# A change to a kernel

A Trainium2 kernel in raw Bass. Each change is traced through the code before it is run; then its result is given, and at the end why.

## The inputs

From the reference program:

~~~python
kernel_name = 'mk_seq_postln_d1_jaxref_r8_83b021'
~~~

The reference program's inputs, by name, type and shape:

~~~text
L0_attn_embeddings: float32 [8, 512, 128]
L0_attn_W_Q: float32 [128, 128]
L0_attn_W_K: float32 [128, 128]
L0_attn_W_V: float32 [128, 128]
L0_ffn_gate_w: float32 [128, 8]
L0_ffn_gate_b: float32 [8]
L0_ffn_w1: float32 [8, 128, 512]
L0_ffn_b1: float32 [8, 512]
L0_ffn_w2: float32 [8, 512, 128]
L0_ffn_b2: float32 [8, 128]
L0_ffn_ln_g: float32 [128]
L0_ffn_ln_b: float32 [128]
~~~

## The kernel

This version passes the check below. Parts that the changes do not touch are left out, as marked.

~~~python
from contextlib import ExitStack
import concourse.bass as bass
from concourse import mybir
F32 = mybir.dt.float32
F16 = mybir.dt.float16
BF16 = mybir.dt.bfloat16
I32 = mybir.dt.int32
U32 = mybir.dt.uint32
U8 = mybir.dt.uint8
ALU = mybir.AluOpType
ACT = mybir.ActivationFunctionType
AX = mybir.AxisListType
P = 128
FIRST = 4
UNROLL = 8
LAG = 4
W1_LAG = 3
AHEAD = 3
W1_AHEAD = 2
TEMPERATURE = 0.9
EPS = 1e-5
BSCALE = 64.0
MASKED = -1e30
RSQRT_MAGIC = float(0x5F3759DF)
def moe_block(nc, emb, W_Q, W_K, W_V, gate_w, gate_b, w1, b1, w2, b2, ln_g, ln_b, out):
    B, S, D = emb.shape
    E, _, F = w1.shape
    TB = S // P
    NT = B * TB
    N = NT * P
    FC = F // P
    TOPK = 2
    SCALE = float(D) ** -0.5
    assert D == P and TB == 4 and E == 8
    PARTS = (4, 6, 7, 8)
    NP = len(PARTS)
    REGION = N + P
    SLOTS = REGION * E + (E - 1) * P
    J = N * TOPK // P + E - 1
    FULL = FIRST * TB * TOPK - (E - 1)
    WHOLE = [b * TB * TOPK + E - 1 for b in PARTS]
    REST = J - FULL
    BODIES = -(-J // UNROLL)
    LAST = J - (BODIES - 1) * UNROLL
    BOUND = FULL // UNROLL
    PADS_IN = BOUND - 1
    BLOCKS = 2 * E - 1
    ROW = D + 2
    GATE, BACK = D, D + 1
    slots = nc.dram_tensor("slots", [SLOTS, ROW], F32, kind="Internal").ap()
    returned = nc.dram_tensor("returned", [TOPK * N + BLOCKS * P, D], F32, kind="Internal").ap()
    ctx = ExitStack()
    with ctx:
        def sb(name, shape, dt=F32):
            return ctx.enter_context(nc.sbuf_tensor(name, shape, dt))
        def sem(name):
            return ctx.enter_context(nc.semaphore(name))
# ... lines 58 to 60 left out
        before = sb("before", [P, P], F16)
# ... lines 62 to 75 left out
        OFF = [P * i * (i + 1) // 2 for i in range(TB + 1)]
# ... lines 77 to 124 left out
        LO = 32
# ... lines 126 to 130 left out
        RING = 4
# ... lines 132 to 136 left out
        h = sb("h", [P, RING, F])
        Y_RING = 16
        y = x[:, 0:Y_RING, :]
        EARLY = 4 * TB
        pair = sb("pair", [P, TOPK, NT, D])
        sum_stats = sb("sum_stats", [P, NT, 6])
        sum_moments = sb("sum_moments", [P, NT, 2])
        sum_var, sum_tmp = sb("sum_var", [P, NT]), sb("sum_tmp", [P, NT])
        sum_rstd, sum_shift = sb("sum_rstd", [P, NT]), sb("sum_shift", [P, NT])
        bank = [ctx.enter_context(nc.psum_tensor(f"bank{i}", [P, 512], F32)) for i in range(8)]
        A0, A1, S01, S2, S3, T0, T1, O = bank
        score = [S01[:, 0:P], S01[:, P:3 * P], S2[:, 0:3 * P], S3[:, 0:4 * P]]
        ps_of_step = (O, A0, T0, T1)
        psH_first, psH = (S2, S3, S01, S2, S3, S01, S2, S3), (S01, S2, S3, A1)
        def psT(s):
            return ps_of_step[(s - AHEAD) % 4][:, 0:P]
        def psY(s):
            return ps_of_step[(s + LAG) % 4][:, P:P + D]
        prefix_psum = A1[:, P:P + (TB + 1) * E]
        const_ready = sem("const_ready")
        ones_ready = sem("ones_ready")
        w_loaded = sem("w_loaded")
        gate_loaded, b1_loaded = sem("gate_loaded"), sem("b1_loaded")
        small_loaded = sem("small_loaded")
        x_loaded = [sem(f"x_loaded{b}") for b in range(B)]
        ew_loaded = sem("ew_loaded")
        wT_psum, wT_ready = sem("wT_psum"), sem("wT_ready")
        m_psum, m_ready = sem("m_psum"), sem("m_ready")
        xT_psum, xT_ready = sem("xT_psum"), sem("xT_ready")
        g_psum, g_ready = sem("g_psum"), sem("g_ready")
        v_psum, v_ready = sem("v_psum"), sem("v_ready")
        scores_psum, negmax_ready = sem("scores_psum"), sem("negmax_ready")
        probs_ready = sem("probs_ready")
        pT_psum, pT_ready = sem("pT_psum"), sem("pT_ready")
        attn_psum, attn_read = sem("attn_psum"), sem("attn_read")
        xn_ready, xnT_psum, xnT_ready = sem("xn_ready"), sem("xnT_psum"), sem("xnT_ready")
        rstd_ready, rows_copied = sem("rstd_ready"), [sem(f"rows_copied{b}") for b in range(B)]
        logits_psum, logits_read = sem("logits_psum"), sem("logits_read")
        gap_ready, egap_ready = sem("gap_ready"), sem("egap_ready")
        both_ready = sem("both_ready")
        route_psum, route_read = sem("route_psum"), sem("route_read")
        dispatch_ready, numbers_ready = sem("dispatch_ready"), sem("numbers_ready")
        pads_known = sem("pads_known")
        dispatched = [sem(f"dispatched{g}") for g in range(2)]
        padded_out = sem("padded_out")
        emptied = sem("emptied")
        bias_loaded, bias_ready = sem("bias_loaded"), sem("bias_ready")
        b1_psum, b1_ready = sem("b1_psum"), sem("b1_ready")
        slot_loaded = [sem(f"slot_loaded{s}") for s in range(UNROLL)]
        slot_read = sem("slot_read")
        wait_held = sem("wait_held")
        w1_ready = sem("w1_ready")
        w1_loaded = [sem(f"w1_loaded{s}") for s in range(UNROLL)]
        first_psum, step_done = sem("first_psum"), sem("step_done")
        slotT_ready, h_ready, y_ready = sem("slotT_ready"), sem("h_ready"), sem("y_ready")
        y_returned = [sem(f"y_returned{s}") for s in range(Y_RING)]
        pair_loaded = [sem(f"pair_loaded{b}") for b in range(B)]
        normed, res_ready = sem("normed"), sem("res_ready")
        aggregated, rooted, scaled = sem("aggregated"), sem("rooted"), sem("scaled")
        late_ready = {b: sem(f"late_ready{b}") for b in (4, 5, 6, 7)}
        stored = sem("stored")
        NCONST, FIRST_CONST = 13 + B, 4
        UNITS = 3
        UNIT = [(0, 1), (2,), (3,)]
        block = ctx.enter_context(nc.Block())
        def xn(t):
            return rows[:, 0, t, 0:D]
        def returns_to(end):
            return [16 * len(range(s, end, Y_RING)) for s in range(Y_RING)]
        LOAD_AT = {b: WHOLE[0] + 15 + b for b in range(4)} | {b: WHOLE[1] + 10 + b for b in (4, 5)}
        LN_B_AT = WHOLE[0] - 3
        FINAL_AT, FINAL_SHARE = WHOLE[0] + 7, 6
        NORM_FROM, NORM_AT, OUT_AT, ROOT_AT = 2 * TB, 55, 67, (52, 65)
        LAST_ACT = TB // 2
        ROOTS = ((0, 4), (0, 6), (4, 6), (6, 7), (6, 7), (7, 8), (7, 8))
        def root_tiles(r):
            return slice(ROOTS[r][0] * TB, ROOTS[r][1] * TB)
        @block.sync
        def _(sp):
            emb_t = emb.rearrange("b (t p) d -> b p t d", p=P)
            def load_x(b):
                sp.dma_start(x[:, b * TB:(b + 1) * TB, :], emb_t[b]).then_inc(x_loaded[b], 16)
            def copy_rows(b):
                tiles = slice(b * TB, (b + 1) * TB)
                sp.wait_ge(xn_ready, b + 1)
                sp.dma_start(rows[:, 1, tiles, 0:D], rows[:, 0, tiles, 0:D]).then_inc(rows_copied[b], 16)
            def fill_pads(e, at):
                sp.dma_start(slots[bass.ds(at, P), :], empty[:, e, :]).then_inc(padded_out, 16)
            def pad_rows():
                sp.wait_ge(pads_known, 1)
                _, at = nc.values_load_multi_w_load_instructions(
                    pad_at[0:1, :], engines=[mybir.EngineType.SP], min_val=0, max_val=SLOTS - P,
                    skip_runtime_bounds_check_because="a region has room for a tile behind its last row")
                return at
            def tile_rows(first, n):
                _, at = nc.values_load_multi_w_load_instructions(
                    row_of[0:1, bass.ds(first, n)], engines=[mybir.EngineType.SP], min_val=0, max_val=SLOTS - P,
                    skip_runtime_bounds_check_because="table_link() computes a tile's first row")
                return at
            def tile_experts(first, n):
                _, e = nc.values_load_multi_w_load_instructions(
                    expert_of[0:1, bass.ds(LAG + first, n)], engines=[mybir.EngineType.SP], min_val=0, max_val=E - 1,
                    skip_runtime_bounds_check_because="table_link() computes 0 .. E - 1")
                return e
            def load_w1(j, e):
                sp.wait_ge(step_done, j - UNROLL + 1)
                sp.dma_start(w1_now[:, j % UNROLL, :], w1[bass.ds(e, 1)].rearrange("a p f -> (a p) f")).then_inc(w1_loaded[j % UNROLL], 16)
            def load_slots(s, at):
                sp.dma_start(slot_x[:, s, :], slots[bass.ds(at, P), :]).then_inc(slot_loaded[s], 16)
            def load_pair(b):
                for k in range(TOPK):
                    sp.dma_start(pair[:, k, b * TB:(b + 1) * TB, :],
                                 returned[k * N + b * S:k * N + (b + 1) * S, :].rearrange("(p t) d -> p t d", p=P)).then_inc(pair_loaded[b], 16)
            def wait_whole(n):
                for r, done in enumerate(returns_to(WHOLE[n])):
                    sp.wait_ge(y_returned[r], done)
            load_x(0)
            sp.dma_start(wq[:], W_Q).then_inc(w_loaded, 16)
            sp.dma_start(wk[:], W_K).then_inc(w_loaded, 16)
            sp.dma_start(wv[:], W_V).then_inc(w_loaded, 16)
            load_x(1)
            sp.dma_start(b1_rows[:], b1.rearrange("e (c p) -> (e c) p", p=P)).then_inc(b1_loaded, 16)
            sp.dma_start(gw[:], gate_w).then_inc(gate_loaded, 16)
            sp.dma_start(gb[:], gate_b.rearrange("(a e) -> a e", a=1).broadcast_to([P, E])).then_inc(gate_loaded, 16)
            load_x(2)
            for r in (0, LO):
                sp.dma_start(bias_f[r:r + E, :], b2).then_inc(bias_loaded, 16)
            for b in range(3, B):
                load_x(b)
            for row, src in ((lng, ln_g), (lnb, ln_b)):
                sp.dma_start(row[:], src.rearrange("(a e) -> a e", a=1).broadcast_to([P, D])).then_inc(small_loaded, 16)
            for e in range(E):
                sp.dma_start(w1_all[:, e, :], w1[e]).then_inc(ew_loaded, 16)
                sp.dma_start(w2_all[:, e * FC * D:(e + 1) * FC * D].rearrange("p (c d) -> p c d", c=FC),
                             w2[e].rearrange("(c p) d -> p c d", p=P)).then_inc(ew_loaded, 16)
            sp.wait_ge(const_ready, NCONST)
            sp.dma_start(slots[REGION * E:SLOTS, :].rearrange("(j p) w -> p j w", p=P), empty[:, E:BLOCKS, :]).then_inc(emptied, 16)
            for b in range(B - 2):
                copy_rows(b)
            sp.wait_ge(numbers_ready, 1)
            first_rows = tile_rows(0, UNROLL)
            sp.wait_ge(dispatched[0], 16 * TOPK * FIRST * TB)
            for s, at in enumerate(first_rows):
                if s == AHEAD + 1:
                    sp.wait_ge(pT_ready, (B - 1) * UNITS + 1)
                elif s == AHEAD + 2:
                    sp.wait_ge(pT_ready, B * UNITS)
                elif s == AHEAD + 3:
                    copy_rows(B - 2)
                load_slots(s, at)
            def body(i):
                tiles = LAST if isinstance(i, int) and i == BODIES - 1 else UNROLL
                at = tile_rows(i * UNROLL, tiles)
                late = isinstance(i, int) and i >= BOUND
                pads = pad_rows() if i == PADS_IN else []
                first_w1 = max(i * UNROLL - W1_LAG, BOUND * UNROLL) if late else 0
                experts = tile_experts(first_w1, i * UNROLL + tiles - W1_LAG - first_w1) if late else []
                for s in range(tiles):
                    j = i * UNROLL + s
                    sp.wait_ge(slot_read, j - (UNROLL - 1))
                    sp.sem_inc(wait_held, 1)
                    if isinstance(i, int) and j == FULL:
                        sp.wait_ge(dispatched[1], 16 * TOPK * (B - FIRST) * TB)
                        sp.wait_ge(padded_out, 16 * E)
                        sp.wait_ge(emptied, 16)
                    load_slots(s, at[s])
                    if i == PADS_IN:
                        fill_pads(s, pads[s])
                    if j == UNROLL + AHEAD - 1:
                        copy_rows(B - 1)
                    if late and j - W1_LAG >= BOUND * UNROLL:
                        load_w1(j - W1_LAG, experts[j - W1_LAG - first_w1])
                    for b, at_j in LOAD_AT.items():
                        if isinstance(i, int) and j == at_j:
                            if b in (0, FIRST):
                                wait_whole(0 if b < FIRST else 1)
                            load_pair(b)
            for i in range(1, BOUND):
                body(i)
            sp.wait_ge(numbers_ready, 2)
            for i in range(BOUND, BODIES):
                body(i)
            for k, e in enumerate(tile_experts(J - W1_LAG, W1_LAG)):
                load_w1(J - W1_LAG + k, e)
            wait_whole(2)
            load_pair(B - 2)
            wait_whole(3)
            load_pair(B - 1)
            out_p = out.rearrange("b (t p) d -> p (b t) d", p=P)
            sp.wait_ge(res_ready, EARLY // 2)
            sp.dma_start(out_p[:, 0:EARLY, :], pair[:, 1, 0:EARLY, :]).then_inc(stored, 16)
            for b, parts in ((4, 1), (5, 1), (6, 1), (7, 2)):
                sp.wait_ge(late_ready[b], parts)
                sp.dma_start(out_p[:, b * TB:(b + 1) * TB, :], pair[:, 1, b * TB:(b + 1) * TB, :]).then_inc(stored, 16)
            sp.wait_ge(stored, 16 * 5)
        @block.tensor
        def _(pe):
            def transpose_x(b):
                pe.wait_ge(x_loaded[b], 16)
                if b:
                    pe.wait_ge(v_ready, b)
                for t in range(TB):
                    m = nc.tensor.transpose(A0[:, t * P:(t + 1) * P], x[:, b * TB + t, :], ident[:])
                m.then_inc(xT_psum, 1)
            def project_g(b):
                pe.wait_ge(xT_ready, b + 1)
                nc.tensor.matmul(A0[:], mqk[:], xT[:], start=True, stop=True).then_inc(g_psum, 1)
            def project_v(b):
                pe.wait_ge(g_ready, b + 1)
                for t in range(TB):
                    m = nc.tensor.matmul(A0[:, t * P:(t + 1) * P], xT[:, t * P:(t + 1) * P], wv[:], start=True, stop=True)
                m.then_inc(v_psum, 1)
            def scores(b):
                pe.wait_ge(g_ready, b + 1)
                if b:
                    pe.wait_ge(probs_ready, b * UNITS)
                for u in range(UNITS):
                    for i in UNIT[u]:
                        nc.tensor.matmul(score[i], gT[:, i * P:(i + 1) * P], xT[:, 0:(i + 1) * P], start=True, stop=False)
                        m = nc.tensor.matmul(score[i][:, i * P:(i + 1) * P], ident_b[:], mask[:], start=False, stop=True)
                    m.then_inc(scores_psum, 1)
            def transpose_probs(b, u):
                bk = (T0, T1, T0)[u]
                pe.wait_ge(probs_ready, b * UNITS + (u + 1))
                if u == 2:
                    pe.wait_ge(pT_ready, b * UNITS + 1)
                elif u == 0 and b:
                    pe.wait_ge(pT_ready, b * UNITS)
                o0 = OFF[UNIT[u][0]]
                for i in UNIT[u]:
                    for j in range(i + 1):
                        o = OFF[i] + j * P
                        m = nc.tensor.transpose(bk[:, o - o0:o - o0 + P], probs[:, o:o + P], ident[:])
                m.then_inc(pT_psum, 1)
            def weigh_values(b, u):
                pe.wait_ge(pT_ready, b * UNITS + (u + 1))
                if u == 0:
                    pe.wait_ge(v_ready, b + 1)
                    if b:
                        pe.wait_ge(attn_read, b)
                for i in UNIT[u]:
                    for j in range(i + 1):
                        o = OFF[i] + j * P
                        m = nc.tensor.matmul(O[:, i * P:(i + 1) * P], probsT[:, o:o + P], v[:, j, :],
                                             start=(j == 0), stop=(j == i))
                if u == UNITS - 1:
                    m.then_inc(attn_psum, 1)
            def transpose_xn(b):
                pe.wait_ge(xn_ready, b + 1)
                if b:
                    pe.wait_ge(logits_read, b)
                    pe.wait_ge(route_read, b)
                else:
                    pe.wait_ge(b1_ready, 1)
                for t in range(TB):
                    m = nc.tensor.transpose(A1[:, t * P:(t + 1) * P], xn(b * TB + t), ident[:])
                m.then_inc(xnT_psum, 1)
            def gate(b):
                pe.wait_ge(xnT_ready, b + 1)
                if b == 0:
                    pe.wait_ge(gate_loaded, 32)
                for t in range(TB):
                    m = nc.tensor.matmul(A1[:, t * E:(t + 1) * E], xnT[:, t * P:(t + 1) * P], gw[:], start=True, stop=True)
                m.then_inc(logits_psum, 1)
            def prefix_sums(b):
                pe.wait_ge(both_ready, b + 1)
                where = prefix_psum
                nc.tensor.matmul(where, before[:], both[:, b % 2, :, :].rearrange("p t e -> p (t e)"), start=True, stop=False)
                for t in range(TB):
                    m = nc.tensor.matmul(where[:, (t + 1) * E:].rearrange("p (t e) -> p t e", e=E), ones_h[:],
                                         both[:, b % 2, t:t + 1, :].broadcast_to([P, TB - t, E]),
                                         start=False, stop=(t == TB - 1))
                m.then_inc(route_psum, 1)
            def transpose_slots(i, s):
                pe.wait_ge(slot_loaded[s], i * 16 + 16)
                if not isinstance(i, int) or i * UNROLL + s - AHEAD >= LAG + 4:
                    pe.wait_ge(y_ready, i * UNROLL + (s - AHEAD - LAG - 3))
                return nc.tensor.transpose(psT(s), slot_x[:, s, 0:D], ident[:])
# ... lines 415 to 462 left out
            def one_hot(e):
                return by_expert[:].bitcast(U8)[:, bass.ds(e[1], 2 * P)].bitcast(F16)
# ... lines 465 to 478 left out
            def contract(j, s, e):
                pe.wait_ge(h_ready, j + 1)
                if not isinstance(j, int) or j > 3:
                    pe.wait_ge(y_ready, j - 3)
                o = psY(s)
                nc.tensor.matmul(o, one_hot(e), bias[:], start=True, stop=False)
                for c in range(FC):
                    w2_c = w2_all[:].bitcast(U8)[:, 4 * c * D:][:, bass.ds(e[0], 4 * D)].bitcast(F32)
                    m = nc.tensor.matmul(o, h[:, s % RING, c * P:(c + 1) * P], w2_c, start=False, stop=(c == FC - 1))
                return m
            def expert_numbers(first, n):
                _, e = nc.values_load_multi_w_load_instructions(expert_of[0:1, bass.ds(first, n)],
                                                                engines=[mybir.EngineType.PE], min_val=0, max_val=E - 1,
                                                                skip_runtime_bounds_check_because="table_link() computes 0 .. E - 1")
                return [(pe.snap(k * (4 * FC * D)), pe.snap(k * (2 * P))) for k in e]
# ... lines 494 to 525 left out
        def _(act):
            def copy_g(b):
                act.wait_ge(g_psum, b + 1)
                nc.scalar.activation(gT[:], A0[:], ACT.Copy).then_inc(g_ready, 1)
            def copy_v(b):
                act.wait_ge(v_psum, b + 1)
                nc.scalar.activation(v[:].rearrange("p t d -> p (t d)"), A0[:], ACT.Copy).then_inc(v_ready, 1)
            def copy_xnT(b):
                act.wait_ge(xnT_psum, b + 1)
                nc.scalar.activation(xnT[:], A1[:], ACT.Copy).then_inc(xnT_ready, 1)
            def copy_probsT(b, u):
                act.wait_ge(pT_psum, b * UNITS + (u + 1))
                a, n = OFF[UNIT[u][0]], OFF[UNIT[u][-1] + 1] - OFF[UNIT[u][0]]
                nc.scalar.activation(probsT[:, a:a + n], (T0, T1, T0)[u][:, 0:n], ACT.Copy).then_inc(pT_ready, 1)
            def normalise_x(b):
                act.wait_ge(rstd_ready, b + 1)
                for t in range(TB):
                    m = nc.scalar.activation(xn(b * TB + t), z[:, t, :], ACT.Identity, bias=shift[:, t:t + 1], scale=rstd[:, t:t + 1])
                m.then_inc(xn_ready, 1)
            def exponentials(b):
                for u in range(UNITS):
                    act.wait_ge(negmax_ready, b * UNITS + (u + 1))
                    for i in UNIT[u]:
                        col = slice(b * TB + i, b * TB + i + 1)
                        m = nc.scalar.activation(probs[:, OFF[i]:OFF[i + 1]], score[i], ACT.Exp,
                                                 bias=negmax[:, col], accum_out=rowsum[:, col])
                    m.then_inc(probs_ready, 1)
            def copy_xT(b):
                act.wait_ge(xT_psum, b + 1)
                nc.scalar.activation(xT[:], A0[:], ACT.Copy).then_inc(xT_ready, 1)
            def gate_tanh(b):
                tiles = slice(b * TB, (b + 1) * TB)
                act.wait_ge(gap_ready, b + 1)
                nc.scalar.activation(egap[:, tiles], gap[:, tiles], ACT.Tanh, scale=0.5 / TEMPERATURE).then_inc(egap_ready, 1)
            def step(b):
# ... lines 561 to 577 left out
                if b < B - 1:
                    copy_v(b + 1)
            act.wait_ge(ones_ready, 1)
            nc.scalar.activation(egap[:, 0:1], ones[:, 0:1], ACT.Exp)
            act.wait_ge(wT_psum, 1)
            nc.scalar.activation(wqkT[:], A1[:, 0:2 * P], ACT.Copy).then_inc(wT_ready, 1)
            act.wait_ge(m_psum, 1)
            nc.scalar.activation(mqk[:], A1[:, 2 * P:3 * P], ACT.Copy, scale=SCALE).then_inc(m_ready, 1)
            copy_xT(0)
# ... lines 587 to 591 left out
            def expert_numbers(first, n):
                _, e = nc.values_load_multi_w_load_instructions(expert_of[0:1, bass.ds(first, n)],
                                                                engines=[mybir.EngineType.Activation], min_val=0, max_val=E - 1,
                                                                skip_runtime_bounds_check_because="table_link() computes 0 .. E - 1")
                return e
            def take_w1(s, e):
                nc.scalar.activation(w1_now[:, s % UNROLL, :], w1_all[:, bass.ds(e, 1), :].rearrange("p a f -> p (a f)"),
                                     ACT.Copy).then_inc(w1_ready, 1)
            def gelu(j, s, first):
                act.wait_ge(step_done, j + 1)
                bank_ = psH_first[s] if isinstance(j, int) and j < UNROLL else psH[s % 4]
                for c in range(FC):
                    cols = slice(c * P, (c + 1) * P)
                    m = nc.scalar.activation(h[:, s % RING, cols], bank_[:, cols], ACT.Gelu,
                                             bias=b1_cols[:, c:][:, bass.ds(first, 1)])
                m.then_inc(h_ready, 1)
            def scale_and_shift(k):
                return nc.scalar.activation(pair[:, 1, k, :], pair[:, 0, k, :], ACT.Identity,
                                            bias=sum_shift[:, k:k + 1], scale=sum_rstd[:, k:k + 1])
            def normalise(t, done):
                scale_and_shift(t)
                scale_and_shift(t + 1).then_inc(done, 1)
            def take_root(r):
                act.wait_ge(aggregated, r + 1)
                tiles = root_tiles(r)
                nc.scalar.activation(sum_var[:, tiles].rearrange("p (t a) -> p t a", a=1), sum_moments[:, tiles, 1:2],
                                     ACT.Sqrt, bias=eps[:]).then_inc(rooted, 1)
            def normalise_late(b, r, done, n=TB):
                act.wait_ge(scaled, r + 1)
                for k in range(b * TB, b * TB + n):
                    m = scale_and_shift(k)
                m.then_inc(done, 1)
            def body(i, first=False, last=False):
                tiles = LAST if last else UNROLL
                late = isinstance(i, int) and i >= BOUND
                n = tiles + W1_AHEAD if not isinstance(i, int) or i < BOUND - 1 else tiles
                e = expert_numbers(i * UNROLL + LAG, n)
                for s in range(tiles):
                    if not late and s + W1_AHEAD < n:
                        take_w1(s + W1_AHEAD, e[s + W1_AHEAD])
                    gelu(i * UNROLL + s, s, act.snap(e[s] * FC))
                    if first and s == 0:
                        normalise_x(B - 1)
                    if first and s == 2:
                        copy_xnT(B - 1)
                    if first and s == 4:
                        gate_tanh(B - 1)
                    if isinstance(i, int):
                        j = i * UNROLL + s
                        if j in ROOT_AT:
                            take_root(ROOT_AT.index(j))
                        if j in (NORM_AT, OUT_AT):
                            act.wait_ge(scaled, 1 if j == NORM_AT else 2)
                        t = NORM_FROM + 2 * (j - NORM_AT)
                        if NORM_FROM <= t < EARLY:
                            normalise(t, normed)
                        if j >= OUT_AT:
                            normalise(2 * (j - OUT_AT), res_ready)
            act.wait_ge(ew_loaded, 16 * 2 * E)
            act.wait_ge(b1_ready, 1)
            act.wait_ge(numbers_ready, 1)
            for s, e in enumerate(expert_numbers(LAG, W1_AHEAD)):
                take_w1(s, e)
            nc.scalar.activation(unused[:], ones[:, 0:1], ACT.Gelu)
            gate_tanh(B - 2)
            body(0, first=True)
            with act.Fori(1, BOUND - 1) as i:
                body(i)
            for i in range(BOUND - 1, BODIES):
                if i == BOUND:
                    act.wait_ge(numbers_ready, 2)
                body(i, last=(i == BODIES - 1))
            take_root(2)
            for t in range(2 * (J - OUT_AT), EARLY, 2):
                normalise(t, res_ready)
            take_root(3)
            normalise_late(4, 2, late_ready[4])
            normalise_late(5, 2, late_ready[5])
            take_root(4)
            take_root(5)
            normalise_late(6, 4, late_ready[6])
            take_root(6)
            normalise_late(7, 6, late_ready[7], LAST_ACT)
        @block.vector
        def _(dve):
            vec = nc.vector
            def maxima(b, u):
                dve.wait_ge(scores_psum, b * UNITS + (u + 1))
                for i in UNIT[u]:
                    m = vec.reduce_max(negmax[:, b * TB + i:b * TB + i + 1], score[i], AX.X, negate=True)
                m.then_inc(negmax_ready, 1)
            def residual(b):
                dve.wait_ge(attn_psum, b + 1)
                vec.reciprocal(rinv[:], rowsum[:, b * TB:(b + 1) * TB])
                dve.drain()
                if b:
                    dve.wait_ge(xn_ready, b)
                for t in range(TB):
                    m = vec.scalar_tensor_tensor(out=z[:, t, :], in0=O[:, t * P:(t + 1) * P], scalar=rinv[:, t:t + 1],
                                                 in1=x[:, b * TB + t, :], op0=ALU.mult, op1=ALU.add)
                m.then_inc(attn_read, 1)
            def rsqrt_step(i, r, variance, tmp):
                if i == 0:
                    vec.tensor_scalar(r.bitcast(I32), variance.bitcast(I32), -0.5, RSQRT_MAGIC, ALU.mult, ALU.add)
                elif i in (1, 5):
                    vec.tensor_tensor(tmp, r, r, ALU.mult)
                elif i == 2:
                    vec.tensor_tensor(tmp, tmp, variance, ALU.mult)
                elif i == 3:
                    vec.scalar_tensor_tensor(out=tmp, in0=tmp, scalar=-10.0 / 3.0, in1=tmp, op0=ALU.add, op1=ALU.mult)
                elif i == 4:
                    vec.scalar_tensor_tensor(out=r, in0=tmp, scalar=5.0, in1=r, op0=ALU.add, op1=ALU.mult)
                elif i == 6:
                    vec.scalar_tensor_tensor(out=tmp, in0=tmp, scalar=-0.5 * 0.375 ** 3, in1=variance, op0=ALU.mult, op1=ALU.mult)
                else:
                    vec.scalar_tensor_tensor(out=r, in0=tmp, scalar=1.5 * 0.375, in1=r, op0=ALU.add, op1=ALU.mult)
            def add_ln_b(b):
                x1 = rows[:, 0, b * TB:(b + 1) * TB, 0:D]
                vec.tensor_tensor(x1, x1, lnb[:].rearrange("p (a d) -> p a d", a=1).broadcast_to([P, TB, D]), ALU.add)
            def copy_slots(j, s):
                if isinstance(j, int) and j < AHEAD:
                    dve.wait_ge(first_psum, j + 1)
                else:
                    dve.wait_ge(step_done, j - (AHEAD - 1))
                vec.tensor_copy(slot_back[:, bass.ds(j, 1)], slot_x[:, s % UNROLL, BACK:ROW])
                vec.tensor_copy(slot_gate[:, j % (2 * UNROLL):j % (2 * UNROLL) + 1], slot_x[:, s % UNROLL, GATE:BACK]).then_inc(slot_read, 1)
                vec.tensor_copy(slot_xT[:, s % RING, :], psT(s)).then_inc(slotT_ready, 1)
            def norm_and_choose(b, norm=True, choose=True, route=None, table=False):
                c = b - 1
                ctiles, buf = slice(c * TB, (c + 1) * TB), c % 2
                if norm:
                    dve.wait_ge(attn_read, b + 1)
                    for t in range(TB):
                        vec.bn_stats(stats[:, t, :], z[:, t, :])
                if route is not None:
                    route_link(route, 0)
                if choose:
                    dve.wait_ge(logits_psum, b)
                    vec.tensor_tensor(logits[:], A1[:, 0:TB * E].rearrange("p (t e) -> p t e", t=TB),
                                      gb[:].rearrange("p (a e) -> p a e", a=1).broadcast_to([P, TB, E]), ALU.add).then_inc(logits_read, 1)
                dve.drain()
                if table:
                    first_table(0)
# ... lines 735 to 739 left out
                if choose:
                    for t in range(TB):
                        vec.max(top[:, t, :], logits[:, t, :])
                dve.drain()
                if table:
                    first_table(1)
# ... lines 746 to 749 left out
                if choose:
                    for t in range(TB):
                        vec.max_index(topi[:, t, :], top[:, t, :], logits[:, t, :])
                    vec.tensor_tensor(gap[:, ctiles].rearrange("p (t a) -> p t a", a=1), top[:, :, 1:2], top[:, :, 0:1],
                                      ALU.subtract).then_inc(gap_ready, 1)
                dve.drain()
                if table:
                    first_table(2)
# ... lines 758 to 766 left out
                if norm:
                    dve.drain()
                    rsqrt_step(1, rstd[:], var[:], square[:])
                if choose:
                    if not norm:
                        dve.drain()
                    vec.tensor_tensor(both[:, buf, 0:TB, :], chosen[:, buf, 0, :, :], chosen[:, buf, 1, :, :], ALU.add).then_inc(both_ready, 1)
                if norm:
                    for i in range(2, 8):
                        dve.drain()
                        if table:
                            first_table(i + 1)
                        rsqrt_step(i, rstd[:], var[:], square[:])
                    dve.drain()
                    vec.scalar_tensor_tensor(out=shift[:].rearrange("p (t a) -> p t a", a=1), in0=moments[:, :, 0:1], scalar=-1.0,
                                             in1=rstd[:].rearrange("p (t a) -> p t a", a=1), op0=ALU.mult, op1=ALU.mult).then_inc(rstd_ready, 1)
            ROUTE_LINKS = 4
# ... lines 784 to 805 left out
            ONE_EXPERT = 65536.0
            def tiles_by(n, m):
                return tile_start[:, 0:n].rearrange("p (t a) -> p t a", a=1).broadcast_to([1, n, m])
            def by_tiles(row, n, m):
                return row.rearrange("p (a e) -> p a e", a=1).broadcast_to([1, n, m])
            def split_found(first, n):
                vec.tensor_scalar(row_of[:, first:first + n], found[:, 0:n], 0xFFFF, None, ALU.bitwise_and)
                vec.tensor_scalar(expert_of[:, LAG + first:LAG + first + n], found[:, 0:n], 16, None,
                                  ALU.logical_shift_right).then_inc(numbers_ready, 1)
# ... lines 815 to 873 left out
            def step(b):
                for u in range(UNITS):
                    if b < B - 1:
                        maxima(b + 1, u)
                    if b > 2:
                        dve.drain()
                        route_link(b - 2, u)
                if b > 2:
                    dve.drain()
                    route_link(b - 2, UNITS)
                residual(b)
# ... lines 885 to 890 left out
            def split_biases():
                dve.wait_ge(bias_loaded, 32)
                low = slice(LO, LO + E)
                vec.tensor_scalar(bias_f[low, :], bias_f[low, :], BSCALE, None, ALU.mult).then_inc(bias_ready, 1)
                vec.tensor_scalar(bias[0:E, :], bias_f[0:E, :], BSCALE, None, ALU.mult).then_inc(bias_ready, 1)
                dve.wait_ge(bias_ready, 2)
                vec.tensor_copy(bias_t[low, :], bias_f[low, :]).then_inc(bias_ready, 1)
                dve.wait_ge(bias_ready, 3)
                vec.tensor_tensor(bias[low, :], bias_f[low, :], bias_t[low, :], ALU.subtract).then_inc(bias_ready, 2)
# ... lines 900 to 916 left out
            def weigh(i, s):
                dve.wait_ge(step_done, i * UNROLL + (s + LAG + 1))
                j = i * UNROLL + s
                if j >= Y_RING:
                    dve.wait_ge(y_returned[j % Y_RING], 16 * (j // Y_RING))
                vec.tensor_scalar(y[:, j % Y_RING, :], psY(s), slot_gate[:, j % (2 * UNROLL):j % (2 * UNROLL) + 1], None, ALU.mult).then_inc(y_ready, 1)
            one = "p (t a) -> p t a"
            def over(row, n):
                return row[:].rearrange("p (a d) -> p a d", a=1).broadcast_to([P, n, D])
            def minus_mean_times_rstd(tiles):
                return vec.scalar_tensor_tensor(out=sum_shift[:, tiles].rearrange(one, a=1), in0=sum_moments[:, tiles, 0:1],
                                                scalar=-1.0, in1=sum_rstd[:, tiles].rearrange(one, a=1),
                                                op0=ALU.mult, op1=ALU.mult)
            def add_pair(b):
                tiles = slice(b * TB, (b + 1) * TB)
                dve.wait_ge(pair_loaded[b], 16 * TOPK)
                vec.tensor_tensor(pair[:, 0, tiles, :], pair[:, 0, tiles, :], pair[:, 1, tiles, :], ALU.add)
            def take_stats(b):
                for t in range(b * TB, (b + 1) * TB):
                    vec.bn_stats(sum_stats[:, t, :], pair[:, 0, t, :])
            def aggregate(b):
                for t in range(b * TB, (b + 1) * TB):
                    m = vec.bn_aggr(sum_moments[:, t, :], sum_stats[:, t, :])
                return m
            def times_g(b):
                z_ = pair[:, 1, b * TB:(b + 1) * TB, :]
                vec.tensor_tensor(z_, z_, over(lng, TB), ALU.mult)
            def plus_x(b):
                tiles = slice(b * TB, (b + 1) * TB)
                vec.tensor_tensor(pair[:, 0, tiles, :], pair[:, 1, tiles, :], rows[:, 0, tiles, 0:D], ALU.add)
            def finish_root(r, shifted=True):
                tiles = root_tiles(r)
                dve.wait_ge(rooted, r + 1)
                m = vec.reciprocal(sum_rstd[:, tiles], sum_var[:, tiles])
                if shifted:
                    dve.drain()
                    m = minus_mean_times_rstd(tiles)
                m.then_inc(scaled, 1)
            def centre_times_g(b):
                for t in range(b * TB, (b + 1) * TB):
                    vec.scalar_tensor_tensor(out=pair[:, 1, t, :], in0=pair[:, 0, t, :], scalar=sum_moments[:, t, 0:1],
                                             in1=lng[:], op0=ALU.subtract, op1=ALU.mult)
            def times_rstd_plus_x(b):
                for t in range(b * TB, (b + 1) * TB):
                    vec.scalar_tensor_tensor(out=pair[:, 0, t, :], in0=pair[:, 1, t, :], scalar=sum_rstd[:, t:t + 1],
                                             in1=rows[:, 0, t, 0:D], op0=ALU.mult, op1=ALU.add)
            def scale_first(b):
                dve.wait_ge(normed, (b - 1) * TB // 2)
                times_g(b)
            HEAD = [("add", 3), ("stats", 4), ("aggregate", 2)]
            FUSED = [("centre", 5), ("rescale", 5), ("stats", 4), ("aggregate", 2)]
            PLAIN = [("scale", 3), ("plus", 3), ("stats", 4), ("aggregate", 2)]
            FINAL = [(what, b, cost) for b in range(4) for what, cost in HEAD]
            FINAL += [("centre", 0, 5), ("centre", 1, 5), ("root", 0, 3)]
            FINAL += [(what, b, cost) for b in (0, 1) for what, cost in FUSED[1:]]
            FINAL += [(what, b, cost) for b in (2, 3) for what, cost in PLAIN]
            FINAL += [(what, b, cost) for b in (4, 5) for what, cost in HEAD]
            FINAL += [("centre", 4, 5), ("centre", 5, 5), ("root", 1, 3)]
            FINAL += [(what, b, cost) for b in (4, 5) for what, cost in FUSED[1:]]
            def finished_by(j):
                share, n = FINAL_SHARE * (j - FINAL_AT), 0
                while n < len(FINAL) and sum(cost for _, _, cost in FINAL[:n + 1]) <= share:
                    n += 1
                return n
            def final_unit(q):
                what, b, _ = FINAL[q]
                again = (what, b) in [(w, c) for w, c, _ in FINAL[:q]]
                dve.drain()
                if what == "add":
                    add_pair(b)
                elif what == "stats":
                    take_stats(b)
                elif what == "aggregate":
                    m = aggregate(b)
                    if (b, again) in ((3, False), (5, False), (5, True)):
                        m.then_inc(aggregated, 1)
                elif what == "centre":
                    centre_times_g(b)
                elif what == "rescale":
                    times_rstd_plus_x(b)
                elif what == "scale":
                    scale_first(b)
                elif what == "plus":
                    plus_x(b)
                else:
                    finish_root(b)
            def take_moments(b):
                dve.drain()
                take_stats(b)
                dve.drain()
                aggregate(b).then_inc(aggregated, 1)
            def last_steps():
                for q in range(finished_by(J), len(FINAL)):
                    final_unit(q)
                add_pair(6)
                take_moments(6)
                finish_root(2)
                centre_times_g(6)
                finish_root(3)
                dve.drain()
                times_rstd_plus_x(6)
                take_moments(6)
                add_pair(7)
                take_moments(7)
                finish_root(4)
                centre_times_g(7)
                finish_root(5)
                dve.drain()
                times_rstd_plus_x(7)
                take_moments(7)
                finish_root(6)
                dve.drain()
                for t in range(7 * TB + LAST_ACT, 8 * TB):
                    m = vec.tensor_scalar(pair[:, 1, t, :], pair[:, 0, t, :], sum_rstd[:, t:t + 1], sum_shift[:, t:t + 1],
                                          ALU.mult, ALU.add)
                m.then_inc(late_ready[7], 1)
            def body(i, first=False, last=False):
                for s in range(LAST if last else UNROLL):
                    if not last or s + AHEAD < LAST:
                        copy_slots(i * UNROLL + s + AHEAD, s + AHEAD)
                    if s >= LAG:
                        weigh(i, s - LAG)
                    elif not first:
                        weigh(i - 1, s - LAG + UNROLL)
                    if first and s == 3:
                        norm_and_choose(B, norm=False)
                    if first and s in (6, 7):
                        for q in (2 * s - 12, 2 * s - 11):
                            dve.drain()
                            route_link(B - 1, q)
                    if isinstance(i, int) and i == 1:
                        for q in ((0, 1, 2, 3), (4, 5), (6, 7), (8,), (9,), (10, 11), (), ())[s]:
                            dve.drain()
                            rest_table(q)
                    j = i * UNROLL + s
                    if j == LN_B_AT:
                        dve.wait_ge(small_loaded, 32)
                        dve.wait_ge(dispatched[0], 16 * TOPK * FIRST * TB)
                        dve.wait_ge(dispatched[1], 16 * TOPK * (B - FIRST) * TB)
                    if LN_B_AT <= j < LN_B_AT + B:
                        add_ln_b(j - LN_B_AT)
                    if j >= FINAL_AT:
                        for q in range(finished_by(j), finished_by(j + 1)):
                            final_unit(q)
            for q in range(ROUTE_LINKS):
                dve.drain()
                route_link(B - 2, q)
            body(0, first=True)
            for i in range(1, BODIES):
                body(i, last=(i == BODIES - 1))
            for j in range(J - LAG, J):
                weigh(j // UNROLL, j % UNROLL)
            last_steps()
        @block.gpsimd
        def _(pool):
            made = sem("made")
            g_ = nc.gpsimd
            g_.memset(ident[:], 0.0).then_inc(made, 1)
            g_.memset(mask[:], 0.0).then_inc(made, 1)
            pool.wait_ge(made, 2)
            g_.affine_select(out=ident[:], in_=ident[:], compare_op=ALU.not_equal, fill=1.0, base=0,
                             pattern=[[-1, P]], channel_multiplier=1).then_inc(const_ready, 1)
            g_.affine_select(out=mask[:], in_=mask[:], compare_op=ALU.is_ge, fill=MASKED, base=0,
                             pattern=[[-1, P]], channel_multiplier=1).then_inc(const_ready, 1)
            g_.memset(before[:], 1.0).then_inc(const_ready, 1)
            pool.wait_ge(const_ready, 3)
            g_.tensor_copy(ident_b[:], ident[:]).then_inc(const_ready, 1)
            g_.affine_select(out=before[:], in_=before[:], compare_op=ALU.is_gt, fill=0.0, base=0,
                             pattern=[[1, P]], channel_multiplier=-1).then_inc(const_ready, 1)
            g_.memset(ones_h[:], 1.0).then_inc(const_ready, 1)
            small = dict(channel_multiplier=0, allow_small_or_imprecise_dtypes=True)
            g_.iota(expert_id[:], [[1, E]], base=0, **small).then_inc(const_ready, 1)
            g_.iota(tile_start[:], [[P, REST]], base=0, **small).then_inc(const_ready, 1)
            g_.iota(first_place[:], [[REGION, E]], base=0, **small).then_inc(const_ready, 1)
            for b in range(B):
                g_.iota(rows[:, :, b * TB:(b + 1) * TB, BACK], [[N, TOPK], [1, TB]], base=b * S, channel_multiplier=TB,
                        allow_small_or_imprecise_dtypes=True).then_inc(const_ready, 1)
            g_.memset(expert_of[:], 0).then_inc(const_ready, 1)
            g_.memset(bias[:], 0.0).then_inc(const_ready, 1)
            g_.memset(empty[:], 0.0).then_inc(made, 1)
            g_.memset(by_expert[:], 0.0).then_inc(made, 1)
            pool.wait_ge(made, 4)
            g_.iota(empty[:, :, BACK], [[P, BLOCKS]], base=TOPK * N, channel_multiplier=1,
                    allow_small_or_imprecise_dtypes=True).then_inc(const_ready, 1)
            hot = by_expert[:].rearrange("p (e m) -> p e m", e=E)
            g_.affine_select(out=hot, in_=hot, compare_op=ALU.not_equal, fill=1.0 / BSCALE, base=0,
                             pattern=[[-1, E], [0, P]], channel_multiplier=1).then_inc(made, 1)
            pool.wait_ge(made, 5)
            g_.affine_select(out=hot, in_=hot, compare_op=ALU.not_equal, fill=1.0 / BSCALE, base=-LO,
                             pattern=[[-1, E], [0, P]], channel_multiplier=1).then_inc(const_ready, 1)
            RETURNS_AHEAD = 3
            def dispatch(b, t):
                for k in range(TOPK):
                    c = k * TB + t
                    g_.indirect_dma_start(slots, bass.IndirectOffsetOnAxis(ap=slot_of[:, b, c:c + 1], axis=0),
                                          rows[:, k, b * TB + t, :], None).then_inc(dispatched[0 if b < FIRST else 1], 16)
            def give_back(j):
                pool.wait_ge(y_ready, j + 1)
                g_.indirect_dma_start(returned, bass.IndirectOffsetOnAxis(ap=slot_back[:, j:j + 1], axis=0),
                                      y[:, j % Y_RING, :], None).then_inc(y_returned[j % Y_RING], 16)
            for b in range(B):
                if b == B - 1:
                    for j in range(RETURNS_AHEAD):
                        give_back(j)
                pool.wait_ge(dispatch_ready, b + 1)
                pool.wait_ge(rows_copied[b], 16)
                for t in range(TB):
                    dispatch(b, t)
            for j in range(RETURNS_AHEAD, J):
                give_back(j)
_INS = ["L0_attn_embeddings", "L0_attn_W_Q", "L0_attn_W_K", "L0_attn_W_V", "L0_ffn_gate_w", "L0_ffn_gate_b",
        "L0_ffn_w1", "L0_ffn_b1", "L0_ffn_w2", "L0_ffn_b2", "L0_ffn_ln_g", "L0_ffn_ln_b"]
def kernel(**inputs):
# ... lines 1130 to 1135 left out
    for name in _INS:
        a = _np.ascontiguousarray(inputs[name])
        arrays[f"in_{name}_dram"] = a
        args.append(nc.dram_tensor(f"in_{name}_dram", a.shape, _mybir.dt.from_np(a.dtype), kind="ExternalInput").ap())
    shape = arrays["in_L0_attn_embeddings_dram"].shape
    args.append(nc.dram_tensor("out_0_dram", shape, _mybir.dt.float32, kind="ExternalOutput").ap())
# ... lines 1142 to 1145 left out
~~~

## The check

Each version is built for the chip and then run in the instruction-level simulator with its race detector on. The run must end, and the outputs must be finite and agree with the reference within bounds. A version can fail by a data race, a semaphore race, a deadlock, NaN or inf, wrong values, a read of memory that it has not written, or a refusal by the build. The simulator fills memory that was never written with NaN and refuses most reads of bytes that still belong to an earlier tile.

## Change 1, to the kernel above

~~~diff
--- before.py
+++ after.py
@@ -192,6 +192,7 @@
         y_returned = [sem(f"y_returned{s}") for s in range(Y_RING)]
         pair_loaded = [sem(f"pair_loaded{b}") for b in range(B)]
         normed, res_ready = sem("normed"), sem("res_ready")
+        act_ready = sem("act_ready")
         aggregated, rooted, scaled = sem("aggregated"), sem("rooted"), sem("scaled")
         late_ready = {b: sem(f"late_ready{b}") for b in (4, 5, 6, 7)}
         stored = sem("stored")
@@ -211,6 +212,10 @@
         ROOTS = ((0, 4), (0, 6), (4, 6), (6, 7), (6, 7), (7, 8), (7, 8))
         def root_tiles(r):
             return slice(ROOTS[r][0] * TB, ROOTS[r][1] * TB)
+        def load_half(queue, b, k):
+            queue.dma_start(pair[:, k, b * TB:(b + 1) * TB, :],
+                            returned[k * N + b * S:k * N + (b + 1) * S, :].rearrange("(p t) d -> p t d", p=P)).then_inc(pair_loaded[b], 16)
+        out_p = out.rearrange("b (t p) d -> p (b t) d", p=P)
         @block.sync
         def _(sp):
             emb_t = emb.rearrange("b (t p) d -> b p t d", p=P)
@@ -245,8 +250,7 @@
                 sp.dma_start(slot_x[:, s, :], slots[bass.ds(at, P), :]).then_inc(slot_loaded[s], 16)
             def load_pair(b):
                 for k in range(TOPK):
-                    sp.dma_start(pair[:, k, b * TB:(b + 1) * TB, :],
-                                 returned[k * N + b * S:k * N + (b + 1) * S, :].rearrange("(p t) d -> p t d", p=P)).then_inc(pair_loaded[b], 16)
+                    load_half(sp, b, k)
             def wait_whole(n):
                 for r, done in enumerate(returns_to(WHOLE[n])):
                     sp.wait_ge(y_returned[r], done)
@@ -321,14 +325,15 @@
             wait_whole(2)
             load_pair(B - 2)
             wait_whole(3)
-            load_pair(B - 1)
-            out_p = out.rearrange("b (t p) d -> p (b t) d", p=P)
+            load_half(sp, B - 1, 0)
             sp.wait_ge(res_ready, EARLY // 2)
             sp.dma_start(out_p[:, 0:EARLY, :], pair[:, 1, 0:EARLY, :]).then_inc(stored, 16)
-            for b, parts in ((4, 1), (5, 1), (6, 1), (7, 2)):
-                sp.wait_ge(late_ready[b], parts)
+            for b in (4, 5, 6):
+                sp.wait_ge(late_ready[b], 1)
                 sp.dma_start(out_p[:, b * TB:(b + 1) * TB, :], pair[:, 1, b * TB:(b + 1) * TB, :]).then_inc(stored, 16)
-            sp.wait_ge(stored, 16 * 5)
+            sp.wait_ge(late_ready[7], 1)
+            sp.dma_start(out_p[:, 7 * TB + LAST_ACT:8 * TB, :], pair[:, 1, 7 * TB + LAST_ACT:8 * TB, :]).then_inc(stored, 16)
+            sp.wait_ge(stored, 16 * 6)
         @block.tensor
         def _(pe):
             def transpose_x(b):
@@ -668,10 +673,15 @@
             normalise_late(4, 2, late_ready[4])
             normalise_late(5, 2, late_ready[5])
             take_root(4)
+            for r, done in enumerate(returns_to(J)):
+                act.wait_ge(y_returned[r], done)
+            load_half(act, B - 1, 1)
             take_root(5)
             normalise_late(6, 4, late_ready[6])
             take_root(6)
-            normalise_late(7, 6, late_ready[7], LAST_ACT)
+            normalise_late(7, 6, act_ready, LAST_ACT)
+            act.wait_ge(act_ready, 1)
+            act.dma_start(out_p[:, 7 * TB:7 * TB + LAST_ACT, :], pair[:, 1, 7 * TB:7 * TB + LAST_ACT, :]).then_inc(stored, 16)
         @block.vector
         def _(dve):
             vec = nc.vector
@@ -1016,9 +1026,10 @@
                 dve.drain()
                 times_rstd_plus_x(6)
                 take_moments(6)
+                finish_root(4)
                 add_pair(7)
                 take_moments(7)
-                finish_root(4)
+                dve.drain()
                 centre_times_g(7)
                 finish_root(5)
                 dve.drain()
~~~

### Trace

1. The hunks in order.
 - Hunk 1 adds one semaphore, `act_ready`.
 - Hunk 2 adds `load_half(queue, b, k)` (one half-pair DMA from `returned` into `pair[:, k, ...]`, incrementing `pair_loaded[b]` by 16) and hoists `out_p`.
 - Hunk 3 makes `load_pair` call `load_half(sp, b, k)`.
 - Hunk 4: SP loads only half 0 of batch 7, stores only tiles 30..31 of it after `late_ready[7]` reaches 1, and waits for `stored` at 96.
 - Hunk 5: ACT waits for every `y_returned`, loads half 1 of batch 7, normalises tiles 28..29 onto `act_ready`, waits, and stores them.
 - Hunk 6: on DVE, `finish_root(4)` moves ahead of `add_pair(7)`, and a `drain` takes its old place.

2. Constants. B = 8, TB = 4, E = 8, N = 4096, so J = 8192/128 + 7 = 71 and `WHOLE` = [39, 55, 63, 71]. `LAST_ACT` = 2. The printed semaphores come to about 121 with `made`; one more is far from the 256 of a NeuronCore. No tensor is added, so SBUF and PSUM do not grow.

3. Names. `load_half` uses `pair`, `returned`, `N`, `S`, `P`, `TB` and `pair_loaded`, all bound above the blocks. `out_p` comes from the argument `out`. Its former definition inside SP is removed and the new one is in the enclosing scope, so SP and ACT both see it. The call `normalise_late(7, 6, act_ready, LAST_ACT)` matches `(b, r, done, n=TB)`. A DMA issued from ACT is a hardware-generated one, and a plain fp32 SBUF/DRAM copy without cast or transpose is within what the Trainium skill's DMA page allows there.

4. Does ACT read `returned` only after all rows are in it? The half k = 1 of batch 7 covers rows 4096 + 3584 to 8191. The writers are `give_back(j)` on GpSimd, j = 0..70, each incrementing `y_returned[j % Y_RING]` by 16. `returns_to(71)` gives 16·5 = 80 for rings 0..6 (j = 0, 16, 32, 48, 64 for ring 0) and 64 for rings 7..15. Those are the totals of all increments ever made, so no later DMA can fill in for an earlier one. The ACT waits stand directly before `load_half(act, B - 1, 1)`. The DRAM read is ordered.

5. `pair_loaded[7]` now receives 16 from the SP queue and 16 from the ACT queue. Can one wait be met by the wrong increments? The only wait is `dve.wait_ge(pair_loaded[b], 16 * TOPK)`, that is 32, the full sum of both DMAs. The Trainium skill's DMA page says that only the full count means landed; 32 cannot be reached without both. Whichever lands first is immaterial. The destinations, `pair[:, 0, 28:32]` and `pair[:, 1, 28:32]`, are disjoint and have no printed earlier user.

6. Could ACT and DVE now wait on each other? `aggregated` reaches 1, 2, 3 in `FINAL` (batches 3, 5, and 5 again), 4 and 5 in the two `take_moments(6)`, and 6 and 7 in the two `take_moments(7)`.
 ACT tail: `take_root(2)` needs 3, `take_root(3)` needs 4, `normalise_late(4, 2)` and `(5, 2)` need `scaled` 3, and `take_root(4)` needs `aggregated` 5. Then come the `y_returned` waits and the load, `take_root(5)` needing 6, `normalise_late(6, 4)` needing `scaled` 5, `take_root(6)` needing 7, and `normalise_late(7, 6)` needing `scaled` 7.
 DVE tail: `finish_root(2)` gives `scaled` 3 and `finish_root(3)` gives 4, the second `take_moments(6)` gives `aggregated` 5, and `finish_root(4)` needs `rooted` 5. That increment is `take_root(4)`, issued before ACT's new waits, so DVE goes on to `add_pair(7)`, which needs ACT's load.

7. What do ACT's new waits need? Only the 71 returns. Those need `y_ready` up to 71, raised by `weigh`, whose last calls `for j in range(J - LAG, J)` precede `last_steps()`. So DVE has already issued them, and GpSimd runs `give_back` to j = 70 with no dependence on the tail. SP issues its half after `wait_whole(3)`, before its `res_ready` wait. `add_pair(7)` gets 32, `aggregated` 6 follows, and the chain ends. There is no cycle.

8. The moved `finish_root(4)`: are its operands safe in the new place? `reciprocal(sum_rstd[:, 24:28], sum_var[:, 24:28])` reads what `take_root(4)` wrote, ordered by `rooted` ≥ 5. It overwrites `sum_rstd[24:28]`, last read by `times_rstd_plus_x(6)`; the two `dve.drain()` inside `take_moments(6)` lie between. `minus_mean_times_rstd` reads `sum_moments` from the last `aggregate(6)` and the fresh `sum_rstd`; the drain inside `finish_root` separates both. The numbering of `scaled` is unchanged: roots 0..6 still finish in order.

9. What used to lie between `take_moments(7)` and `centre_times_g(7)` was the removed call's drain. `centre_times_g(7)` reads `sum_moments[:, 28:32, 0:1]` as a pointer scalar, freshly written by `bn_aggr`; the Trainium skill warns that such a read is stale without a separation. The added `dve.drain()` stands there. `add_pair(7)` itself starts on the wait for 32 and touches only `pair` tiles 28..31, disjoint from `sum_shift[24:28]`.

10. Does the earlier `scaled` 5 expose batch 6? ACT's `normalise_late(6, 4)` reads `pair[:, 0, 24:28]`, written by `times_rstd_plus_x(6)`, and overwrites `pair[:, 1, 24:28]`, read by that same instruction. Both precede the increment on DVE, with drains between. Afterwards DVE writes only the columns and tiles of batch 7. Ordered.

11. ACT's reuse of batch 7. ACT writes `pair[:, 1, 28:30]` after `scaled` ≥ 7, which follows DVE's centre and rescale over those tiles, themselves behind `pair_loaded[7]` ≥ 32. So ACT's own load is ordered before its later writes through DVE. DVE's last loop writes tiles 30..31, disjoint from them.

12. The stores. On ACT, `scale_and_shift(29)` carries `act_ready`; tile 28 is the ACTIVATE before it on the same strict-FIFO queue, so waiting on the second's completion covers both. A wait is present, which matters because program order alone would not hold a DMA back behind an ACTIVATE. SP's tiles 30..31 wait on `late_ready[7]` ≥ 1; its sole increment is now DVE's final `m`, since the ACT increment moved to `act_ready`. The old threshold of 2 went with it.

13. `stored`: SP issues early (tiles 0..15), batches 4, 5 and 6, and tiles 30..31: five; ACT issues one. The total is 6·16 = 96, equal to the wait. The tiles 0..15, 16..27, 28..29 and 30..31 cover all 32 of the output once, so no output row is left unwritten.

14. Parts of `body`, `route_link` and others are not printed, but the altered lines are in the tail, after those loops.

15. Weighing. Counts, drains and cross-engine chains all close. The riskiest new access is ACT's DMA read of `returned` into `pair[:, 1, 28:32]`; `act.wait_ge(y_returned[r], done)` closes its source side and `add_pair`'s wait for 32 its destination side. The forecast is a pass, with slight doubt left for a detector rule on semaphores fed by two queues.

Verdict before the run: it passes the check (chance of passing: 91 in 100).

### Result

The version passed the check.

## Why change 1 passed

A near version failed with a data race:

~~~text
RaceCondition: Single-core race (core 0)
READ(sum_moments) without proper synchronization with prior op WRITE(sum_moments) which is DVE instruction #895, but this READ is only synchronized with DVE instructions through #894.
Prior Instruction I-7108 : DVE BNStatsAggregate out=[dt.float32@sum_moments_set+56:[[64, 128], [1, 2]]] in=[dt.float32@sum_stats_set+168:[[192, 128], [1, 6]]] 
[cut]
~~~

From that version to this one:

~~~diff
--- before.py
+++ after.py
@@ -1030,4 +1030,5 @@
                 add_pair(7)
                 take_moments(7)
+                dve.drain()
                 centre_times_g(7)
                 finish_root(5)
~~~

The easiest place to break was DVE's tail. Before the change, `finish_root(4)` stood between `take_moments(7)` and `centre_times_g(7)`, and its internal `dve.drain()` also separated the `bn_aggr` writes of batch 7 from the reads `scalar=sum_moments[:, t, 0:1]`. Moving the call ahead of `add_pair(7)` took that separation away; the added `dve.drain()` restores it.

The near version lacks only that line. Its message names the write as a BNStatsAggregate at `sum_moments_set+56`: two values per tile make that tile 28, and `sum_stats_set+168` at six per tile agrees. The reader's line is cut; it is likely the first instruction of `centre_times_g(7)`. "DVE instruction #895" against "through #894" says that no later drain or wait covers the write.

The rule comes from the message: order on one DVE queue does not count as synchronisation. The Trainium skill's Vector page agrees that the pipeline flush does not make a same-engine read-after-write safe, but reports that one intervening DVE op removed the measured staleness. Here three ops separate each tile's write and read, so harm on a chip from the near version is open (not run).

The ACT load holds too: all `returns_to(J)` totals are waited for, and DVE waits for both halves with `16 * TOPK`.

The trace in hindsight. Step 9 decided it: it saw that the removed call's drain had separated `bn_aggr` from `centre_times_g(7)`, and that the added `dve.drain()` takes its place. The near version's race on `sum_moments` tile 28 confirms this. Only step 14 is loose: it puts all altered lines in the tail, but hunks 1 to 3 alter definitions, and `load_pair` is also called in SP's `body` at `LOAD_AT`, where `load_half(sp, b, k)` issues the same DMAs as before. The recounts agree: 121 semaphores before the change, J = 71, `y_returned` totals of 80 for rings 0..6 and 64 for the rest, and 6·16 = 96 for `stored`. Step 15 called the ACT load the riskiest access, while the known failure lies at the drain that step 9 had closed. Its doubt about one semaphore fed from two queues is settled for the checker by the pass. No step rested on left-out lines; step 14 only set them aside.

To carry over. When a call is moved out from between a DVE write and a later DVE read, check whether a drain inside that call was also what separated those two, and that another drain or wait now stands there.
